# A change to a kernel

A Trainium2 kernel in Tile for eight cores. Each change is traced through the code before it is run; then its result is given, and at the end why.

## The inputs

From the reference program:

~~~python
kernel_name = 'mk_adj_preln_d1_adj_r2_a637f5'
_drawn_inputs = setup_float32
def setup_float32(seed: int=0):
    np.random.seed(seed)
    _w = jnp.asarray
    def _rec_inputs():
        import jax
        import jax.numpy as jnp
        _gk = jax.random.key(0)
        x = -0.0005207 + 1.001 * jax.random.normal(jax.random.fold_in(_gk, 1), (4096, 256), jnp.float32)
        _a = jax.random.bernoulli(jax.random.fold_in(_gk, 2), 0.00390625, (4096, 4096))
        _af = _a.astype(jnp.float32)
        adj = _af
        return (x, adj)
    x, adj = _rec_inputs()
    def _L0_gnn_setup():
        import jax, jax.numpy as jnp
        import numpy as np
        N = 2048
        INPUT_DIM = 256
        KEY_DIM = 64
        OUT_DIM = 256
        N_HEADS = 8
        IDENTITY_BIAS = 0.01
        MASK_VAL = 1e+16
        def _xavier(key, shape, gain=np.sqrt(2.0)):
            std = gain * np.sqrt(2.0 / (shape[-2] + shape[-1]))
            return jax.random.normal(key, shape, dtype=jnp.float32) * np.float32(std)
        key = jax.random.key(0)
        kx, ka, kk, kq, kv, ko = jax.random.split(key, 6)
        node_matrix = jax.random.normal(kx, (N, INPUT_DIM), dtype=jnp.float32)
        adjacency_matrix = jax.random.bernoulli(ka, 0.01, (N, N)).astype(jnp.float32)
        Wks = _xavier(kk, (N_HEADS, INPUT_DIM, KEY_DIM))
        Wqs = _xavier(kq, (N_HEADS, INPUT_DIM, KEY_DIM))
        Wvs = _xavier(kv, (N_HEADS, INPUT_DIM, KEY_DIM))
        Wo = _xavier(ko, (N_HEADS, KEY_DIM, OUT_DIM))
        return {'node_matrix': node_matrix, 'adjacency_matrix': adjacency_matrix, 'Wks': Wks, 'Wqs': Wqs, 'Wvs': Wvs, 'Wo': Wo}
    _L0_gnn_all = _L0_gnn_setup()
    _L0_gnn_in = {k: v for k, v in _L0_gnn_all.items() if k in ('Wks', 'Wqs', 'Wvs', 'Wo')}
    del _L0_gnn_all
    return {'x': x, 'adj': adj, 'L0_gnn_Wks': _L0_gnn_in['Wks'], 'L0_gnn_Wqs': _L0_gnn_in['Wqs'], 'L0_gnn_Wvs': _L0_gnn_in['Wvs'], 'L0_gnn_Wo': _L0_gnn_in['Wo']}
def setup_float32(seed=0):
    import zlib
    import numpy as np
    out = dict(_drawn_inputs(seed))
    spreads = {}
    factors = {}
    for name, (base, spread) in spreads.items():
        noise = np.random.default_rng([zlib.crc32(name.encode()), seed]).standard_normal(out[name].shape)
        drawn = base * np.exp(spread * noise) if base else spread * noise
        out[name] = jnp.asarray(drawn.astype(out[name].dtype))
    for name, factor in factors.items():
        out[name] = (out[name] * factor).astype(out[name].dtype)
    return out
def setup_inputs():
    return {k: jnp.asarray(v).astype(jnp.bfloat16) for k, v in setup_float32(0).items()}
~~~

## The kernel

This version passes the check below.

~~~python
import concourse.bass as bass
import concourse.tile as tile
from concourse import mybir
from concourse.masks import make_identity
BF = mybir.dt.bfloat16
F32 = mybir.dt.float32
ACTF = mybir.ActivationFunctionType
ALU = mybir.AluOpType
AX = mybir.AxisListType
H, D, KD, NQ, NK = 8, 256, 64, 512, 4096
NS = 8
EXP001 = 1.0100501670841680
def input_shard_spec():
    rows = (("core_a", "core_b", "hbm"), None)
    return {"x": rows, "adj": rows}
def kernel(tc, ins, outs):
    nc = tc.nc
    x, adj = ins["x"], ins["adj"]
    wk, wq, wv, wo = (ins["L0_gnn_" + n] for n in ("Wks", "Wqs", "Wvs", "Wo"))
    out = outs[0]
    groups = [list(range(8))]
    from contextlib import ExitStack
    with ExitStack() as ctx:
        const = ctx.enter_context(tc.tile_pool(name="const", bufs=1))
        work = ctx.enter_context(tc.tile_pool(name="work", bufs=2))
        stage = ctx.enter_context(tc.tile_pool(name="stage", bufs=4))
        ppool = ctx.enter_context(tc.tile_pool(name="p", bufs=4))
        spsum = ctx.enter_context(tc.tile_pool(name="s", bufs=2, space=bass.MemoryType.PSUM))
        opsum = ctx.enter_context(tc.tile_pool(name="o", bufs=2, space=bass.MemoryType.PSUM))
        x_sb = const.tile([128, 4, D], BF, name="x_sb")
        nc.sync.dma_start(out=x_sb[:], in_=x[:, :].rearrange("(t p) d -> p t d", p=128))
        wk_sb = const.tile([128, 2, H, KD], BF, name="wk_sb")
        wq_sb = const.tile([128, 2, H, KD], BF, name="wq_sb")
        wv_sb = const.tile([128, 2, H, KD], BF, name="wv_sb")
        for c in range(2):
            for w_sb, w, eng in ((wk_sb, wk, nc.scalar), (wv_sb, wv, nc.gpsimd), (wq_sb, wq, nc.scalar)):
                eng.dma_start(out=w_sb[:, c], in_=w[:, c * 128:(c + 1) * 128, :].rearrange("h p k -> p h k"))
        adjn = []
        for b in range(4):
            a = stage.tile([128, 4, 1024], BF, name=f"adjn{b}", tag="stage")
            nc.sync.dma_start(out=a[:], in_=adj[:, b * 1024:(b + 1) * 1024].rearrange("(t p) c -> p t c", p=128))
            adjn.append(a)
        wo_sb = const.tile([128, 4, D], BF, name="wo_sb")
        nc.gpsimd.dma_start(out=wo_sb[:], in_=wo[:, :, :].rearrange("(g h) k o -> (h k) g o", h=2))
        ident = const.tile([128, 128], BF, name="ident")
        make_identity(nc, ident[:])
        eye = const.tile([128, 128], F32, name="eye")
        nc.gpsimd.tensor_scalar(out=eye[:], in0=ident[:], scalar1=EXP001, scalar2=0.0, op0=ALU.mult, op1=ALU.add)
        onehot = const.tile([128, 16], F32, name="onehot")
        nc.gpsimd.memset(onehot[:], 0.0)
        nc.gpsimd.memset(onehot[:, 7:8], 1.0)
        mine = const.tile([128, NS], F32, name="mine")
        pid = nc.vector.partition_id()
        nc.vector.tensor_copy(out=mine[:], in_=onehot[:, bass.ds(7 - pid, NS)])
        stats = const.tile([128, 4, 6], F32, name="stats")
        mv = const.tile([128, 4, 2], F32, name="mv")
        rstd = const.tile([128, 4], F32, name="rstd")
        h_sb = const.tile([128, 4, D], BF, name="h_sb")
        epst = const.tile([128, 1], F32, name="epst")
        nc.vector.memset(epst[:], 1e-5)
        for t in range(4):
            nc.vector.bn_stats(out=stats[:, t], in_=x_sb[:, t])
            nc.vector.bn_aggr(out=mv[:, t], in_=stats[:, t])
        nc.scalar.activation(out=rstd[:], in_=mv[:, :, 1], func=ACTF.Sqrt, bias=epst[:])
        nc.vector.reciprocal(out=rstd[:], in_=rstd[:])
        hT = const.tile([128, 2, NQ], BF, name="hT")
        for t in range(4):
            nc.vector.tensor_scalar(out=h_sb[:, t], in0=x_sb[:, t], scalar1=mv[:, t, 0:1], scalar2=rstd[:, t:t + 1],
                                    op0=ALU.subtract, op1=ALU.mult)
        tp = spsum.tile([128, 2, NQ], BF, name="tp", tag="s")
        for c in range(2):
            for t in range(4):
                nc.tensor.transpose(tp[:, c, t * 128:(t + 1) * 128], h_sb[:, t, c * 128:(c + 1) * 128], ident[:])
        nc.vector.tensor_scalar_max(out=hT[:], in0=tp[:], scalar1=0.0)
        kv_loc = [const.tile([128, 1280], BF, name=f"kvl{g}") for g in range(4)]
        kv_all = [const.tile([128, NS, 1280], BF, name=f"kva{g}") for g in range(4)]
        qT = const.tile([128, H, NQ], BF, name="qT")
        for g in range(4):
            vv = kv_loc[g][:, 512:1280].rearrange("p (l s k) -> p l s k", l=4, s=3)
            nc.gpsimd.memset(vv[:, :, 1, :], 1.0)
        vps = [None] * 4
        def k_pair(g):
            ps = opsum.tile([128, 2, 256], F32, name="kps", tag="o")
            for hh in range(2):
                for par in range(2):
                    for c in range(2):
                        rhs = hT[:, c].rearrange("p (j r i) -> p r j i", j=2, r=2)[:, par]
                        nc.tensor.matmul(ps[par * 64:(par + 1) * 64, hh], lhsT=wk_sb[:, c, 2 * g + hh], rhs=rhs,
                                         start=(c == 0), stop=(c == 1))
            nc.vector.tensor_copy(out=kv_loc[g][:, 0:512], in_=ps[:].rearrange("p h k -> p (h k)"))
        def v_pair(g):
            ps = opsum.tile([128, 4, 128], F32, name="vps", tag="o")
            for l in range(4):
                for c in range(2):
                    nc.tensor.matmul(ps[:, l], lhsT=hT[:, c, l * 128:(l + 1) * 128],
                                     rhs=wv_sb[:, c, 2 * g:2 * g + 2].rearrange("p h k -> p (h k)"),
                                     start=(c == 0), stop=(c == 1))
            vv = kv_loc[g][:, 512:1280].rearrange("p (l s k) -> p l s k", l=4, s=3)
            for hh in range(2):
                nc.scalar.copy(out=vv[:, :, 2 * hh, :], in_=ps[:, :, hh * 64:(hh + 1) * 64])
        def q_head(h):
            ps = opsum.tile([128, NQ], F32, name="qps", tag="o")
            for par in range(2):
                for c in range(2):
                    nc.tensor.matmul(ps[par * 64:(par + 1) * 64], lhsT=wq_sb[:, c, h], rhs=hT[:, c],
                                     start=(c == 0), stop=(c == 1))
            nc.vector.tensor_scalar_mul(out=qT[:, h], in0=ps[:], scalar1=KD ** -0.5)
        with tc.collective(replica_groups=groups, shared_outs=[t[:] for t in kv_all], sems=4) as cc:
            for g in range(4):
                k_pair(g)
                v_pair(g)
                cc.remote_dma_broadcast_einops(kv_all[g][:], kv_loc[g][:], remote_sem=cc.sems[g],
                                               repeat="R p f -> S p R f")
                if g == 0:
                    q_head(0)
                    q_head(1)
            for g in range(4):
                cc.wait_inc(cc.sems[g], 16, acquire=[kv_all[g][:]])
        mT = [const.tile([128, 8, NQ], BF, name=f"mT{b}") for b in range(4)]
        for b in range(4):
            for half in range(2):
                s = b * 2 + half
                ps = spsum.tile([128, 4, NQ], BF, name="mps", tag="s")
                for l in range(4):
                    for t in range(4):
                        nc.tensor.transpose(ps[:, l, t * 128:(t + 1) * 128],
                                            adjn[b][:, t, (half * 4 + l) * 128:(half * 4 + l + 1) * 128], ident[:])
                dst = mT[b][:, half * 4:half * 4 + 4]
                if half == 0:
                    nc.scalar.copy(out=dst, in_=ps[:])
                else:
                    nc.vector.tensor_copy(out=dst, in_=ps[:])
                fl = dst.rearrange("p l q -> p (l q)")
                for l in range(4):
                    dg = dst[:, l, l * 128:(l + 1) * 128]
                    nc.vector.scalar_tensor_tensor(out=dg, in0=eye[:], scalar=mine[:, s:s + 1], in1=dg,
                                                   op0=ALU.mult, op1=ALU.max)
        for h in range(2, H):
            q_head(h)
        chunks = [(i, min(i + 3, 32)) for i in range(0, 32, 3)]
        units = [(h, a, b) for h in range(H) for a, b in chunks]
        on = [const.tile([128, NQ], BF, name=f"on{g}") for g in range(4)]
        acc = const.tile([128, 4, D], F32, name="acc")
        fin = const.tile([128, 4, D], BF, name="fin")
        o_ps = {}
        s_of, p_of = {}, {}
        def qk(u):
            h, a, b = u
            ps = spsum.tile([128, 3, NQ], F32, name="sps", tag="s")
            for i, kt in enumerate(range(a, b)):
                s, l = divmod(kt, 4)
                par, j = l % 2, l // 2
                col = (h % 2) * 256 + j * 128
                nc.tensor.matmul(ps[:, i], lhsT=kv_all[h // 2][par * 64:(par + 1) * 64, s, col:col + 128],
                                 rhs=qT[par * 64:(par + 1) * 64, h], start=True, stop=True)
            s_of[u] = ps
        def ex(u):
            h, a, b = u
            n = b - a
            p = ppool.tile([128, 3, NQ], BF, name="pt", tag="p")
            nc.scalar.activation(out=p[:, :n], in_=s_of.pop(u)[:, :n], func=ACTF.Exp)
            kt = a
            while kt < b:
                e = min(b, (kt // 8 + 1) * 8)
                nc.vector.tensor_tensor(out=p[:, kt - a:e - a], in0=p[:, kt - a:e - a],
                                        in1=mT[kt // 8][:, kt % 8:kt % 8 + e - kt], op=ALU.mult)
                kt = e
            p_of[u] = p
        def pv(u):
            h, a, b = u
            if a == 0:
                o_ps[h] = [opsum.tile([128, NQ], F32, name=f"ops{i}", tag="o") for i in range(2)]
            p = p_of.pop(u)
            for i, kt in enumerate(range(a, b)):
                s, l = divmod(kt, 4)
                col = 512 + l * 192 + (h % 2) * 64
                for half in range(2):
                    r = slice(half * 64, half * 64 + 64)
                    nc.tensor.matmul(o_ps[h][half][:], lhsT=kv_all[h // 2][r, s, col:col + 128], rhs=p[r, i],
                                     start=(kt == 0), stop=(kt == 31))
            if b == 32:
                norm(h)
        def norm(h):
            lo, hi = o_ps.pop(h)
            t = work.tile([128, NQ], F32, name="osum")
            nc.vector.tensor_copy(out=t[:], in_=lo[:])
            nc.vector.tensor_add(out=t[:], in0=t[:], in1=hi[:])
            vo, so = (0, 64) if h % 2 == 0 else (64, 0)
            rc = work.tile([128, NQ], F32, name="rc")
            nc.vector.reciprocal(out=rc[vo:vo + 64], in_=t[so:so + 64])
            nc.vector.tensor_mul(out=on[h // 2][vo:vo + 64], in0=t[vo:vo + 64], in1=rc[vo:vo + 64])
            if h == 5:
                proj(0, 3, x_sb, acc)
            if h == 7:
                proj(3, 4, acc, fin)
        def proj(g0, g1, base, dst):
            ps = spsum.tile([128, 4, D], F32, name="prj", tag="s")
            for t in range(4):
                for g in range(g0, g1):
                    nc.tensor.matmul(ps[:, t], lhsT=on[g][:, t * 128:(t + 1) * 128], rhs=wo_sb[:, g],
                                     start=(g == g0), stop=(g == g1 - 1))
            nc.vector.tensor_add(out=dst[:], in0=ps[:], in1=base[:])
        LEAD = 2
        for i, u in enumerate(units):
            qk(u)
            ex(u)
            if i >= LEAD:
                pv(units[i - LEAD])
        for u in units[-LEAD:]:
            pv(u)
        every = [stage.tile([128, NS, 2 * D], BF, name=f"every{i}", tag="stage") for i in range(2)]
        ov = out[:, :].rearrange("(r t p) d -> p r t d", r=8, p=128)
        with tc.collective(replica_groups=groups, shared_outs=[e[:] for e in every], sems=2) as cc:
            for i in range(2):
                cc.remote_dma_broadcast_einops(every[i][:], fin[:, 2 * i:2 * i + 2].rearrange("p t d -> p (t d)"),
                                               remote_sem=cc.sems[i], repeat="R p f -> S p R f")
            for i in range(2):
                cc.wait_inc(cc.sems[i], 16, acquire=[every[i][:]])
        for i in range(2):
            for t in range(2):
                (nc.sync if t == 0 else nc.scalar).dma_start(
                    out=ov[:, :, 2 * i + t], in_=every[i][:, :, t * D:(t + 1) * D])
~~~

## The check

Each version is built for the chip and then run in the instruction-level simulator with its race detector on. The run must end, and the outputs must be finite and agree with the reference within bounds. A version can fail by a data race, a semaphore race, a deadlock, NaN or inf, wrong values, a read of memory that it has not written, or a refusal by the build. The simulator fills memory that was never written with NaN and refuses most reads of bytes that still belong to an earlier tile. Tile gives a tile its slot at its first write; tiles of one tag take their slots in the order in which the code first writes them, while other ready work may be reordered; a deadlock over slots is found when the kernel is built.

## Change 1, to the kernel above

~~~diff
--- before.py
+++ after.py
@@ -1,3 +1,4 @@
+from contextlib import ExitStack
 import concourse.bass as bass
 import concourse.tile as tile
 from concourse import mybir
@@ -9,214 +10,283 @@
 AX = mybir.AxisListType
 H, D, KD, NQ, NK = 8, 256, 64, 512, 4096
 NS = 8
+VW = 129
 EXP001 = 1.0100501670841680
+PBUFS = 9
 def input_shard_spec():
     rows = (("core_a", "core_b", "hbm"), None)
     return {"x": rows, "adj": rows}
 def kernel(tc, ins, outs):
+    with ExitStack() as ctx:
+        body(tc, ins, outs, ctx)
+def body(tc, ins, outs, ctx):
     nc = tc.nc
     x, adj = ins["x"], ins["adj"]
     wk, wq, wv, wo = (ins["L0_gnn_" + n] for n in ("Wks", "Wqs", "Wvs", "Wo"))
     out = outs[0]
     groups = [list(range(8))]
-    from contextlib import ExitStack
-    with ExitStack() as ctx:
-        const = ctx.enter_context(tc.tile_pool(name="const", bufs=1))
-        work = ctx.enter_context(tc.tile_pool(name="work", bufs=2))
-        stage = ctx.enter_context(tc.tile_pool(name="stage", bufs=4))
-        ppool = ctx.enter_context(tc.tile_pool(name="p", bufs=4))
-        spsum = ctx.enter_context(tc.tile_pool(name="s", bufs=2, space=bass.MemoryType.PSUM))
-        opsum = ctx.enter_context(tc.tile_pool(name="o", bufs=2, space=bass.MemoryType.PSUM))
-        x_sb = const.tile([128, 4, D], BF, name="x_sb")
-        nc.sync.dma_start(out=x_sb[:], in_=x[:, :].rearrange("(t p) d -> p t d", p=128))
-        wk_sb = const.tile([128, 2, H, KD], BF, name="wk_sb")
-        wq_sb = const.tile([128, 2, H, KD], BF, name="wq_sb")
-        wv_sb = const.tile([128, 2, H, KD], BF, name="wv_sb")
-        for c in range(2):
-            for w_sb, w, eng in ((wk_sb, wk, nc.scalar), (wv_sb, wv, nc.gpsimd), (wq_sb, wq, nc.scalar)):
-                eng.dma_start(out=w_sb[:, c], in_=w[:, c * 128:(c + 1) * 128, :].rearrange("h p k -> p h k"))
-        adjn = []
-        for b in range(4):
-            a = stage.tile([128, 4, 1024], BF, name=f"adjn{b}", tag="stage")
-            nc.sync.dma_start(out=a[:], in_=adj[:, b * 1024:(b + 1) * 1024].rearrange("(t p) c -> p t c", p=128))
-            adjn.append(a)
-        wo_sb = const.tile([128, 4, D], BF, name="wo_sb")
-        nc.gpsimd.dma_start(out=wo_sb[:], in_=wo[:, :, :].rearrange("(g h) k o -> (h k) g o", h=2))
-        ident = const.tile([128, 128], BF, name="ident")
-        make_identity(nc, ident[:])
-        eye = const.tile([128, 128], F32, name="eye")
-        nc.gpsimd.tensor_scalar(out=eye[:], in0=ident[:], scalar1=EXP001, scalar2=0.0, op0=ALU.mult, op1=ALU.add)
-        onehot = const.tile([128, 16], F32, name="onehot")
-        nc.gpsimd.memset(onehot[:], 0.0)
-        nc.gpsimd.memset(onehot[:, 7:8], 1.0)
-        mine = const.tile([128, NS], F32, name="mine")
-        pid = nc.vector.partition_id()
-        nc.vector.tensor_copy(out=mine[:], in_=onehot[:, bass.ds(7 - pid, NS)])
-        stats = const.tile([128, 4, 6], F32, name="stats")
-        mv = const.tile([128, 4, 2], F32, name="mv")
-        rstd = const.tile([128, 4], F32, name="rstd")
-        h_sb = const.tile([128, 4, D], BF, name="h_sb")
-        epst = const.tile([128, 1], F32, name="epst")
-        nc.vector.memset(epst[:], 1e-5)
-        for t in range(4):
-            nc.vector.bn_stats(out=stats[:, t], in_=x_sb[:, t])
-            nc.vector.bn_aggr(out=mv[:, t], in_=stats[:, t])
-        nc.scalar.activation(out=rstd[:], in_=mv[:, :, 1], func=ACTF.Sqrt, bias=epst[:])
-        nc.vector.reciprocal(out=rstd[:], in_=rstd[:])
-        hT = const.tile([128, 2, NQ], BF, name="hT")
-        for t in range(4):
+    const = ctx.enter_context(tc.tile_pool(name="const", bufs=1))
+    work = ctx.enter_context(tc.tile_pool(name="work", bufs=2))
+    stage = ctx.enter_context(tc.tile_pool(name="stage", bufs=6))
+    ppool = ctx.enter_context(tc.tile_pool(name="p", bufs=PBUFS))
+    spsum = ctx.enter_context(tc.tile_pool(name="s", bufs=2, space=bass.MemoryType.PSUM))
+    opsum = ctx.enter_context(tc.tile_pool(name="o", bufs=2, space=bass.MemoryType.PSUM))
+    ctx.enter_context(tc.manual_schedule())
+    def after(a, b, reason):
+        tc.add_manual_dep(a.ins, b.ins.name,
+                          mybir.DependencyInfo(mybir.DependencyClass.Sync, mybir.DependencyReason.DATA),
+                          reason=reason)
+    x_sb = const.tile([128, 4, D], BF, name="x_sb")
+    nc.sync.dma_start(out=x_sb[:], in_=x[:, :].rearrange("(t p) d -> p t d", p=128))
+    wk_sb = const.tile([128, H, 2, KD], BF, name="wk_sb")
+    wq_sb = const.tile([128, H, 2, KD], BF, name="wq_sb")
+    wv_sb = const.tile([128, H, 2, KD], BF, name="wv_sb")
+    for w_sb, w in ((wk_sb, wk), (wv_sb, wv), (wq_sb, wq)):
+        nc.sync.dma_start(out=w_sb[:].rearrange("p h c k -> p h (c k)"),
+                          in_=w[:, :, :].rearrange("h (p c) k -> p h (c k)", c=2))
+    adjn, adj_dma = [], []
+    def load_adj(b):
+        a = stage.tile([128, 4, NQ], BF, name=f"adjn{b}", tag="stage")
+        adj_dma.append(nc.sync.dma_start(
+            out=a[:], in_=adj[:, b * NQ:(b + 1) * NQ].rearrange("(t p) c -> p t c", p=128)))
+        adjn.append(a)
+    load_adj(0)
+    load_adj(1)
+    epst = const.tile([128, 1], F32, name="epst")
+    nc.vector.memset(epst[:], 1e-5)
+    warm = const.tile([128, 1], F32, name="warm")
+    nc.scalar.activation(out=warm[:], in_=epst[:], func=ACTF.Sqrt)
+    ident = const.tile([128, 128], BF, name="ident")
+    make_identity(nc, ident[:])
+    eye = const.tile([128, 128], BF, name="eye")
+    nc.gpsimd.tensor_scalar(out=eye[:], in0=ident[:], scalar1=EXP001, scalar2=0.0, op0=ALU.mult, op1=ALU.add)
+    onehot = const.tile([128, 16], F32, name="onehot")
+    nc.gpsimd.memset(onehot[:], 0.0)
+    nc.gpsimd.memset(onehot[:, 7:8], 1.0)
+    mine = const.tile([128, NS], F32, name="mine")
+    pid = nc.vector.partition_id()
+    nc.vector.tensor_copy(out=mine[:], in_=onehot[:, bass.ds(7 - pid, NS)])
+    k_loc = [const.tile([128, 512], BF, name=f"kl{g}") for g in range(4)]
+    v_loc = [const.tile([128, 4, VW], BF, name=f"vl{g}") for g in range(4)]
+    k_all = [const.tile([128, NS, 512], BF, name=f"ka{g}") for g in range(4)]
+    v_all = [const.tile([128, NS, 4 * VW], BF, name=f"va{g}") for g in range(4)]
+    for g in range(4):
+        nc.gpsimd.memset(v_loc[g][:, :, 64:65], 1.0)
+    stats = const.tile([128, 4, 6], F32, name="stats")
+    mv = const.tile([128, 4, 2], F32, name="mv")
+    rstd = const.tile([128, 4], F32, name="rstd")
+    nmr = const.tile([128, 4], F32, name="nmr")
+    h_sb = const.tile([128, 4, D], BF, name="h_sb")
+    for t in range(4):
+        nc.vector.bn_stats(out=stats[:, t], in_=x_sb[:, t])
+    for t in range(4):
+        nc.vector.bn_aggr(out=mv[:, t], in_=stats[:, t])
+    nc.scalar.activation(out=rstd[:], in_=mv[:, :, 1], func=ACTF.Sqrt, bias=epst[:])
+    nc.vector.reciprocal(out=rstd[:], in_=rstd[:])
+    nc.vector.scalar_tensor_tensor(out=nmr[:], in0=mv[:, :, 0], scalar=-1.0, in1=rstd[:], op0=ALU.mult, op1=ALU.mult)
+    hT = const.tile([128, 2, NQ], BF, name="hT")
+    tp = spsum.tile([128, 2, NQ], BF, name="tp", tag="s")
+    for t in (0, 2, 1, 3):
+        if t < 2:
             nc.vector.tensor_scalar(out=h_sb[:, t], in0=x_sb[:, t], scalar1=mv[:, t, 0:1], scalar2=rstd[:, t:t + 1],
                                     op0=ALU.subtract, op1=ALU.mult)
-        tp = spsum.tile([128, 2, NQ], BF, name="tp", tag="s")
+        else:
+            nc.scalar.activation(out=h_sb[:, t], in_=x_sb[:, t], func=ACTF.Identity, scale=rstd[:, t:t + 1],
+                                 bias=nmr[:, t:t + 1])
+        hv = h_sb[:, t].rearrange("p (d c) -> p c d", c=2)
         for c in range(2):
+            nc.tensor.transpose(tp[:, c, t * 128:(t + 1) * 128], hv[:, c], ident[:])
+    nc.vector.tensor_scalar_max(out=hT[:, 0], in0=tp[:, 0], scalar1=0.0)
+    nc.scalar.activation(out=hT[:, 1], in_=tp[:, 1], func=ACTF.Relu)
+    nc.scalar.activation(out=warm[:], in_=epst[:], func=ACTF.Exp)
+    qT = const.tile([128, H, NQ], BF, name="qT")
+    def copy(eng, out, in_):
+        return nc.scalar.copy(out=out, in_=in_) if eng is nc.scalar else eng.tensor_copy(out=out, in_=in_)
+    def k_pair(g, eng):
+        ps = opsum.tile([128, 2, 256], F32, name="kps", tag="o")
+        for hh in range(2):
+            for c in range(2):
+                for par in range(2):
+                    rhs = hT[:, c].rearrange("p (j r i) -> p r j i", j=2, r=2)[:, par]
+                    nc.tensor.matmul(ps[par * 64:(par + 1) * 64, hh], lhsT=wk_sb[:, 2 * g + hh, c], rhs=rhs,
+                                     start=(c == 0), stop=(c == 1))
+        return copy(eng, k_loc[g][:], ps[:].rearrange("p h k -> p (h k)"))
+    def v_pair(g, eng):
+        ps = opsum.tile([128, 4, 2, 64], F32, name="vps", tag="o")
+        for l in range(4):
+            for c in range(2):
+                nc.tensor.matmul(ps[:, l], lhsT=hT[:, c, l * 128:(l + 1) * 128],
+                                 rhs=wv_sb[:, 2 * g:2 * g + 2, c], start=(c == 0), stop=(c == 1))
+        o = v_loc[g][:]
+        copy(eng, o[:, :, 0:64], ps[:, :, 0])
+        return copy(eng, o[:, :, 65:129], ps[:, :, 1])
+    def q_head(h, eng):
+        ps = opsum.tile([128, NQ], F32, name="qps", tag="o")
+        for c in range(2):
+            for par in range(2):
+                nc.tensor.matmul(ps[par * 64:(par + 1) * 64], lhsT=wq_sb[:, h, c], rhs=hT[:, c],
+                                 start=(c == 0), stop=(c == 1))
+        if eng is nc.scalar:
+            nc.scalar.mul(out=qT[:, h], in_=ps[:], mul=KD ** -0.5)
+        else:
+            nc.vector.tensor_scalar_mul(out=qT[:, h], in0=ps[:], scalar1=KD ** -0.5)
+    mT = const.tile([128, 32 * NQ + NQ], BF, name="mT")
+    def mask(s):
+        ps = spsum.tile([128, 4, NQ], BF, name="mps", tag="s")
+        for l in range(4):
             for t in range(4):
-                nc.tensor.transpose(tp[:, c, t * 128:(t + 1) * 128], h_sb[:, t, c * 128:(c + 1) * 128], ident[:])
-        nc.vector.tensor_scalar_max(out=hT[:], in0=tp[:], scalar1=0.0)
-        kv_loc = [const.tile([128, 1280], BF, name=f"kvl{g}") for g in range(4)]
-        kv_all = [const.tile([128, NS, 1280], BF, name=f"kva{g}") for g in range(4)]
-        qT = const.tile([128, H, NQ], BF, name="qT")
-        for g in range(4):
-            vv = kv_loc[g][:, 512:1280].rearrange("p (l s k) -> p l s k", l=4, s=3)
-            nc.gpsimd.memset(vv[:, :, 1, :], 1.0)
-        vps = [None] * 4
-        def k_pair(g):
-            ps = opsum.tile([128, 2, 256], F32, name="kps", tag="o")
-            for hh in range(2):
-                for par in range(2):
-                    for c in range(2):
-                        rhs = hT[:, c].rearrange("p (j r i) -> p r j i", j=2, r=2)[:, par]
-                        nc.tensor.matmul(ps[par * 64:(par + 1) * 64, hh], lhsT=wk_sb[:, c, 2 * g + hh], rhs=rhs,
-                                         start=(c == 0), stop=(c == 1))
-            nc.vector.tensor_copy(out=kv_loc[g][:, 0:512], in_=ps[:].rearrange("p h k -> p (h k)"))
-        def v_pair(g):
-            ps = opsum.tile([128, 4, 128], F32, name="vps", tag="o")
-            for l in range(4):
-                for c in range(2):
-                    nc.tensor.matmul(ps[:, l], lhsT=hT[:, c, l * 128:(l + 1) * 128],
-                                     rhs=wv_sb[:, c, 2 * g:2 * g + 2].rearrange("p h k -> p (h k)"),
-                                     start=(c == 0), stop=(c == 1))
-            vv = kv_loc[g][:, 512:1280].rearrange("p (l s k) -> p l s k", l=4, s=3)
-            for hh in range(2):
-                nc.scalar.copy(out=vv[:, :, 2 * hh, :], in_=ps[:, :, hh * 64:(hh + 1) * 64])
-        def q_head(h):
-            ps = opsum.tile([128, NQ], F32, name="qps", tag="o")
-            for par in range(2):
-                for c in range(2):
-                    nc.tensor.matmul(ps[par * 64:(par + 1) * 64], lhsT=wq_sb[:, c, h], rhs=hT[:, c],
-                                     start=(c == 0), stop=(c == 1))
-            nc.vector.tensor_scalar_mul(out=qT[:, h], in0=ps[:], scalar1=KD ** -0.5)
-        with tc.collective(replica_groups=groups, shared_outs=[t[:] for t in kv_all], sems=4) as cc:
-            for g in range(4):
-                k_pair(g)
-                v_pair(g)
-                cc.remote_dma_broadcast_einops(kv_all[g][:], kv_loc[g][:], remote_sem=cc.sems[g],
-                                               repeat="R p f -> S p R f")
-                if g == 0:
-                    q_head(0)
-                    q_head(1)
-            for g in range(4):
-                cc.wait_inc(cc.sems[g], 16, acquire=[kv_all[g][:]])
-        mT = [const.tile([128, 8, NQ], BF, name=f"mT{b}") for b in range(4)]
-        for b in range(4):
-            for half in range(2):
-                s = b * 2 + half
-                ps = spsum.tile([128, 4, NQ], BF, name="mps", tag="s")
-                for l in range(4):
-                    for t in range(4):
-                        nc.tensor.transpose(ps[:, l, t * 128:(t + 1) * 128],
-                                            adjn[b][:, t, (half * 4 + l) * 128:(half * 4 + l + 1) * 128], ident[:])
-                dst = mT[b][:, half * 4:half * 4 + 4]
-                if half == 0:
-                    nc.scalar.copy(out=dst, in_=ps[:])
-                else:
-                    nc.vector.tensor_copy(out=dst, in_=ps[:])
-                fl = dst.rearrange("p l q -> p (l q)")
-                for l in range(4):
-                    dg = dst[:, l, l * 128:(l + 1) * 128]
-                    nc.vector.scalar_tensor_tensor(out=dg, in0=eye[:], scalar=mine[:, s:s + 1], in1=dg,
-                                                   op0=ALU.mult, op1=ALU.max)
-        for h in range(2, H):
-            q_head(h)
-        chunks = [(i, min(i + 3, 32)) for i in range(0, 32, 3)]
-        units = [(h, a, b) for h in range(H) for a, b in chunks]
-        on = [const.tile([128, NQ], BF, name=f"on{g}") for g in range(4)]
-        acc = const.tile([128, 4, D], F32, name="acc")
-        fin = const.tile([128, 4, D], BF, name="fin")
-        o_ps = {}
-        s_of, p_of = {}, {}
-        def qk(u):
-            h, a, b = u
-            ps = spsum.tile([128, 3, NQ], F32, name="sps", tag="s")
-            for i, kt in enumerate(range(a, b)):
-                s, l = divmod(kt, 4)
-                par, j = l % 2, l // 2
-                col = (h % 2) * 256 + j * 128
-                nc.tensor.matmul(ps[:, i], lhsT=kv_all[h // 2][par * 64:(par + 1) * 64, s, col:col + 128],
-                                 rhs=qT[par * 64:(par + 1) * 64, h], start=True, stop=True)
-            s_of[u] = ps
-        def ex(u):
-            h, a, b = u
-            n = b - a
-            p = ppool.tile([128, 3, NQ], BF, name="pt", tag="p")
-            nc.scalar.activation(out=p[:, :n], in_=s_of.pop(u)[:, :n], func=ACTF.Exp)
-            kt = a
-            while kt < b:
-                e = min(b, (kt // 8 + 1) * 8)
-                nc.vector.tensor_tensor(out=p[:, kt - a:e - a], in0=p[:, kt - a:e - a],
-                                        in1=mT[kt // 8][:, kt % 8:kt % 8 + e - kt], op=ALU.mult)
-                kt = e
-            p_of[u] = p
-        def pv(u):
-            h, a, b = u
-            if a == 0:
-                o_ps[h] = [opsum.tile([128, NQ], F32, name=f"ops{i}", tag="o") for i in range(2)]
-            p = p_of.pop(u)
-            for i, kt in enumerate(range(a, b)):
-                s, l = divmod(kt, 4)
-                col = 512 + l * 192 + (h % 2) * 64
-                for half in range(2):
-                    r = slice(half * 64, half * 64 + 64)
-                    nc.tensor.matmul(o_ps[h][half][:], lhsT=kv_all[h // 2][r, s, col:col + 128], rhs=p[r, i],
-                                     start=(kt == 0), stop=(kt == 31))
-            if b == 32:
-                norm(h)
-        def norm(h):
-            lo, hi = o_ps.pop(h)
-            t = work.tile([128, NQ], F32, name="osum")
-            nc.vector.tensor_copy(out=t[:], in_=lo[:])
-            nc.vector.tensor_add(out=t[:], in0=t[:], in1=hi[:])
-            vo, so = (0, 64) if h % 2 == 0 else (64, 0)
-            rc = work.tile([128, NQ], F32, name="rc")
-            nc.vector.reciprocal(out=rc[vo:vo + 64], in_=t[so:so + 64])
-            nc.vector.tensor_mul(out=on[h // 2][vo:vo + 64], in0=t[vo:vo + 64], in1=rc[vo:vo + 64])
-            if h == 5:
-                proj(0, 3, x_sb, acc)
-            if h == 7:
-                proj(3, 4, acc, fin)
-        def proj(g0, g1, base, dst):
-            ps = spsum.tile([128, 4, D], F32, name="prj", tag="s")
-            for t in range(4):
-                for g in range(g0, g1):
-                    nc.tensor.matmul(ps[:, t], lhsT=on[g][:, t * 128:(t + 1) * 128], rhs=wo_sb[:, g],
-                                     start=(g == g0), stop=(g == g1 - 1))
-            nc.vector.tensor_add(out=dst[:], in0=ps[:], in1=base[:])
-        LEAD = 2
-        for i, u in enumerate(units):
-            qk(u)
-            ex(u)
-            if i >= LEAD:
-                pv(units[i - LEAD])
-        for u in units[-LEAD:]:
+                nc.tensor.transpose(ps[:, l, t * 128:(t + 1) * 128],
+                                    adjn[s][:, t, l * 128:(l + 1) * 128], ident[:])
+        nc.vector.tensor_copy(out=mT[:, s * 2048:(s + 1) * 2048], in_=ps[:].rearrange("p l q -> p (l q)"))
+        dg = mT[:, s * 2048:s * 2048 + 2560].rearrange("p (l q) -> p l q", l=4)[:, :, 0:128]
+        nc.vector.scalar_tensor_tensor(out=dg, in0=eye[:].unsqueeze(1).broadcast_to([128, 4, 128]),
+                                       scalar=mine[:, s:s + 1], in1=dg, op0=ALU.mult, op1=ALU.max)
+    def send(dst, src, sem):
+        n = cc.remote_dma_broadcast_einops(dst[:], src, remote_sem=cc.sems[sem], repeat="R p f -> S p R f")
+        cc.wait_inc(cc.sems[sem], n, acquire=[dst[:]])
+        return cc.last_trigger
+    def send_k(g):
+        return send(k_all[g], k_loc[g][:], g)
+    def send_v(g):
+        return send(v_all[g], v_loc[g][:].rearrange("p l k -> p (l k)"), 4 + g)
+    wo_sb = const.tile([128, 4, D], BF, name="wo_sb")
+    cctx = tc.collective(replica_groups=groups, shared_outs=[t[:] for t in k_all + v_all], sems=8)
+    cc = cctx.__enter__()
+    k_pair(0, nc.vector)
+    t0 = send_k(0)
+    v_pair(0, nc.scalar)
+    send_v(0)
+    for b in range(2, 8):
+        load_adj(b)
+        after(adj_dma[b], t0, "queue behind the first exchange")
+    nc.sync.dma_start(out=wo_sb[:], in_=wo[:, :, :].rearrange("(g h) k o -> (h k) g o", h=2))
+    q_head(0, nc.vector)
+    q_head(1, nc.scalar)
+    mask(0)
+    k_pair(1, nc.scalar)
+    v_pair(1, nc.scalar)
+    mask(1)
+    k_pair(2, nc.scalar)
+    v_pair(2, nc.scalar)
+    k_pair(3, nc.scalar)
+    v_pair(3, nc.scalar)
+    for h in range(2, H):
+        q_head(h, nc.scalar if h < 4 else nc.vector)
+    units = [(h, a, min(a + 3, 32), 0, 4) for h in range(H - 1) for a in range(0, 32, 3)]
+    units += [(H - 1, a, min(a + 12, 32), t, t + 1) for t in range(4) for a in range(0, 32, 12)]
+    onat = [const.tile([128, 4, 128], BF, name=f"onat{g}") for g in range(4)]
+    on = [const.tile([128, NQ], BF, name=f"on{g}") for g in range(4)]
+    acc = const.tile([128, 4, D], F32, name="acc")
+    fin = const.tile([128, 4, D], BF, name="fin")
+    o_ps, s_of, p_of = {}, {}, {}
+    def qk(u):
+        h, a, b, t0, t1 = u
+        g, w = h // 2, (t1 - t0) * 128
+        ps = spsum.tile([128, 1536], F32, name="sps", tag="s")
+        for i, kt in enumerate(range(a, b)):
+            s, l = divmod(kt, 4)
+            par, j = l % 2, l // 2
+            r = slice(par * 64, par * 64 + 64)
+            c0 = (h % 2) * 256 + j * 128
+            nc.tensor.matmul(ps[:, i * w:(i + 1) * w], lhsT=k_all[g][r, s, c0:c0 + 128],
+                             rhs=qT[r, h, t0 * 128:t1 * 128], start=True, stop=True)
+        s_of[u] = ps
+    def ex(u):
+        h, a, b, t0, t1 = u
+        n = (b - a) * (t1 - t0) * 128
+        p = ppool.tile([128, 1536], BF, name="pt", tag="p")
+        nc.scalar.activation(out=p[:, :n], in_=s_of.pop(u)[:, :n], func=ACTF.Exp)
+        p_of[u] = p
+    def mul(u, eng):
+        h, a, b, t0, t1 = u
+        w = (t1 - t0) * 128
+        pf = p_of[u][:, :(b - a) * w]
+        m = mT[:, a * NQ:b * NQ]
+        if w < NQ:
+            pf = pf.rearrange("p (k q) -> p k q", q=w)
+            m = m.rearrange("p (k q) -> p k q", q=NQ)[:, :, t0 * 128:t1 * 128]
+        eng.tensor_tensor(out=pf, in0=pf, in1=m, op=ALU.mult)
+    def pv(u):
+        h, a, b, t0, t1 = u
+        g, w = h // 2, (t1 - t0) * 128
+        if a == 0:
+            o_ps[h, t0] = opsum.tile([128, NQ], F32, name="ops", tag="o")
+        o = o_ps[h, t0]
+        p = p_of.pop(u)
+        for i, kt in enumerate(range(a, b)):
+            s, l = divmod(kt, 4)
+            c0 = l * VW + (h % 2) * 64
+            for t in range(t1 - t0):
+                nc.tensor.matmul(o[:, t * 65:t * 65 + 65], lhsT=p[:, i * w + t * 128:i * w + t * 128 + 128],
+                                 rhs=v_all[g][:, s, c0:c0 + 65], start=(kt == 0 and t == 0), stop=(kt == 31 and t == t1 - t0 - 1))
+        if b == 32:
+            norm(h, t0, t1)
+    def norm(h, t0, t1):
+        n = t1 - t0
+        o = o_ps[h, t0][:, :n * 65].rearrange("p (t k) -> p t k", k=65)
+        sc, vc = (64, 0) if h % 2 == 0 else (0, 1)
+        rc = work.tile([128, 4], F32, name="rc")
+        nc.vector.reciprocal(out=rc[:, :n], in_=o[:, :, sc])
+        nc.vector.tensor_tensor(out=onat[h // 2][:, t0:t1, (h % 2) * 64:(h % 2) * 64 + 64], in0=o[:, :, vc:vc + 64],
+                                in1=rc[:, :n].unsqueeze(2).broadcast_to([128, n, 64]), op=ALU.mult)
+    def flip(h, t0, t1):
+        g, n = h // 2, t1 - t0
+        ps = o_ps[h, t0][:].bitcast(BF)
+        for t in range(t0, t1):
+            nc.tensor.transpose(ps[:, (t - t0) * 128:(t - t0 + 1) * 128], onat[g][:, t], ident[:])
+        nc.vector.tensor_copy(out=on[g][:, t0 * 128:t1 * 128], in_=ps[:, :n * 128])
+    def proj(g0, g1, t0, t1, key, base, dst):
+        n = t1 - t0
+        ps = o_ps[key][:].rearrange("p (t d) -> p t d", d=D)[:, 2 - n:]
+        for t in range(t0, t1):
+            for g in range(g0, g1):
+                nc.tensor.matmul(ps[:, t - t0], lhsT=on[g][:, t * 128:(t + 1) * 128], rhs=wo_sb[:, g],
+                                 start=(g == g0), stop=(g == g1 - 1))
+        nc.vector.tensor_add(out=dst[:, t0:t1], in0=ps, in1=base[:, t0:t1])
+    extra = {}
+    def at(i, f, *a):
+        extra.setdefault(i, []).append((f, a))
+    for s in range(2, 8):
+        at((s - 2) * 1 + 1, mask, s)
+    for g in range(1, 4):
+        at(11 * (g - 1) + 2, send_k, g)
+        at(11 * (g - 1) + 2, send_v, g)
+    N = len(units)
+    im = ip = 0
+    for i in range(N + 12):
+        if i < N:
+            if i == 0:
+                qk(units[0])
+            if i + 1 < N:
+                qk(units[i + 1])
+            ex(units[i])
+        for f, a in extra.get(i, []):
+            f(*a)
+        mlag, plag = (2, 6) if i < 11 else (0, 5) if i < 22 else (0, 3)
+        while im <= min(i - mlag, N - 1):
+            mul(units[im], nc.gpsimd if im % 7 == 3 and im < N - 6 else nc.vector)
+            im += 1
+        while ip <= min(i - plag, N - 1):
+            u = units[ip]
             pv(u)
-        every = [stage.tile([128, NS, 2 * D], BF, name=f"every{i}", tag="stage") for i in range(2)]
-        ov = out[:, :].rearrange("(r t p) d -> p r t d", r=8, p=128)
-        with tc.collective(replica_groups=groups, shared_outs=[e[:] for e in every], sems=2) as cc:
-            for i in range(2):
-                cc.remote_dma_broadcast_einops(every[i][:], fin[:, 2 * i:2 * i + 2].rearrange("p t d -> p (t d)"),
-                                               remote_sem=cc.sems[i], repeat="R p f -> S p R f")
-            for i in range(2):
-                cc.wait_inc(cc.sems[i], 16, acquire=[every[i][:]])
-        for i in range(2):
-            for t in range(2):
-                (nc.sync if t == 0 else nc.scalar).dma_start(
-                    out=ov[:, :, 2 * i + t], in_=every[i][:, :, t * D:(t + 1) * D])
+            if u[2] == 32:
+                h, _, _, q0, q1 = u
+                if h == 7:
+                    at(i + 1, flip, h, q0, q1)
+                    at(i + 1, proj, 3, 4, q0, q1, (h, q0), acc, fin)
+                elif h % 2 == 1:
+                    at(i + 2, flip, h, 0, 4)
+                if h == 5:
+                    at(i + 4, proj, 0, 3, 0, 2, (5, 0), x_sb, acc)
+                    at(i + 6, proj, 0, 3, 2, 4, (5, 0), x_sb, acc)
+            ip += 1
+    cctx.__exit__(None, None, None)
+    every = [stage.tile([128, NS, D], BF, name=f"every{i}", tag="stage") for i in range(4)]
+    ov = out[:, :].rearrange("(r t p) d -> p r t d", r=8, p=128)
+    with tc.collective(replica_groups=groups, shared_outs=[e[:] for e in every], sems=4) as cc:
+        for t in range(4):
+            cc.remote_dma_broadcast_einops(every[t][:], fin[:, t], remote_sem=cc.sems[t], repeat="R p f -> S p R f")
+        for t in range(4):
+            cc.wait_inc(cc.sems[t], 16, acquire=[every[t][:]])
+    for t in range(4):
+        nc.sync.dma_start(out=ov[:, :, t], in_=every[t][:])
~~~

### Trace

**Step 1. Hunks in order.**
- Head: `VW = 129`, `PBUFS = 9`. Pools: `stage` bufs 4 to 6, `p` bufs 4 to 9. `manual_schedule()` is entered, and a helper `after` adds manual dependencies.
- Weights take the layout `[128, H, 2, KD]` with input row = 2p + c. Adjacency becomes eight `[128, 4, 512]` tiles, tag "stage". `eye` becomes bf16.
- `kv_loc`/`kv_all` split into `k_loc`, `v_loc`, `k_all`, `v_all`, with one ones column per key tile.
- LayerNorm is split over two engines; the transposes take stride-2 columns.
- `mT` becomes one tile of 33·512 columns; `mask(s)` handles one shard.
- Eight semaphores in one long collective, with sends inside the unit loop.
- Units: heads 0..6 in 3-key-tile units, head 7 in 12-key-tile units of 128 queries. `qk`, `ex`, `mul`, `pv`, `norm`, `flip`, `proj` are rewritten; `flip` and `proj` reuse the `o_ps` banks.
- Output: four exchanges through `every[0..3]`.

**Step 2. Space.** Per partition in bytes: x 2048, three weights 6144, `ident`+`eye` 512, `k_loc` 4096, `v_loc` 4128, `k_all` 32768, `v_all` 33024, `h_sb`+`hT` 4096, `qT` 8192, `mT` 33792, `wo_sb` 2048, `onat`+`on` 8192, `acc` 4096, `fin` 2048, stage 6·4096 = 24576, p 9·3072 = 27648. The sum is 197408 plus a few hundred. The usable space is about 208 KiB, so it fits. PSUM: "s" 2 × 3 banks, "o" 2 × 1 bank, 8 in all.

**Step 3. Does the row permutation agree on both operands?** The weights use `"h (p c) k -> p h (c k)"`, so partition p, index c is row 2p+c. `hv = ...rearrange("p (d c) -> p c d", c=2)` puts column 2d+c on partition d after the transpose. The same row is contracted on both sides, so the sums agree.

**Step 4. Accumulation flags in the projections.** In `k_pair` the order is hh, c, par. At c=0, par 0 clears quadrants 0-1 and par 1 clears quadrants 2-3; at c=1 each adds. The hh=1 start clears bits of the finished hh=0 only. `q_head` has the same shape. `v_pair` finishes each l before the next start. All contract over 128 rows.

**Step 5. V columns.** `v_loc` per l: 0..63 the even head, 64 ones, 65..128 the odd head; every column is written. In `pv`, `c0 = l * VW + (h % 2) * 64` with 65 columns gives (v, 1) for even and (1, v) for odd heads. `sc, vc = (64, 0)` or `(0, 1)` matches.

**Step 6. Does `start=(kt == 0 and t == 0)` lose t=1..3?** The t=0 start clears the bits of the whole bank on all quadrants. At kt=0 the t=1..3 columns (65..259) find clear bits and overwrite; later ones add. This is the first idiom that the Trainium skill's PSUM page allows for groups sharing a bank in disjoint columns. `norm` reads only n·65 columns.

**Step 7. Mask bounds and order.** `dg` for s=7 starts at 14336 and spans 2560, ending at 16896 = 33·512. The step is 640 = 512+128, so l=3 ends at 2048 inside the shard; the pad is never read. `mask(s)` runs at i = s−1. `mul` of unit u runs at u+2 while i < 11 and needs s up to (3u+2)//4: u=2 needs mask(2), issued at i=1, and u=10 needs mask(7), issued at i=6. At i=11 the lag drops to 0, after all the masks.

**Step 8. Slots of "s", "p" and "o".** At i=1 `qk(units[2])` takes the slot freed by ex(0); after ex(1), `mask(2)` takes the other. At i=2 `qk(units[3])` takes the slot freed by mask(2)'s vector copy, already issued. `p` holds at most about 7 of 9. For "o", (5,0) is used until its i+6 projection; head 7's first `pv` comes 12 units after head 5's last. (7,0) gets `flip` and `proj` at i+1, and (7,2) is first written at i+4. The last `proj` runs at N+3, inside `range(N + 12)`.

**Step 9. Stage slots.** Eight `adjn` tiles have six slots. `load_adj(6)` is written before `mask(0)`, whose transposes free slot 0. On engine queues this resolves: the sync queue waits, while PE's `q_head` and `mask(0)` need only loads 0 and 1. Whether `manual_schedule` keeps order per engine or globally is not visible; a global order would make this a slot deadlock. It stays a secondary risk.

**Step 10. `flip` and `proj` in the `o_ps` bank.** For head 5, `flip` writes 512 bf16 = the first 1 KiB after `norm` read the bank; `proj` with n=2 comes later and covers both halves. For head 7, `flip` uses the first 256 bytes and `proj` the second half. Each goes through the same tile, so writes and reads are ordered. Contraction is over 128 rows there, so only one row tile is involved.

**Step 11. Score banks, ordinary units.** `w` = 512, so i = 0, 1, 2 fill banks 0, 1, 2 of the slot. kt=0 contracts partitions 0..63 (par 0), kt=1 partitions 64..127 (par 1), kt=2 par 0. Different row tiles land in different banks.

**Step 12. Score banks, head 7.** A first trip is (7, 0, 12, 0, 1): `w = 128`, and `ps[:, i * w:(i + 1) * w]` puts kt=0..3 at columns 0..511, all in bank 0. `par` = l % 2 = 0, 1, 0, 1, so `lhsT=k_all[g][r, s, c0:c0 + 128]` alternates rows 0..63 and 64..127. All outputs span 128 partitions. A middle trip, a=12 at t=2, has the same pattern; the last, a=24, fills banks 0 and 1 with four each.

Is anything between kt=0 and kt=1? Both are adjacent TensorE instructions with only queue order. The Trainium skill's PSUM page says that different row tiles may not access one PSUM bank at the same time, that software must keep them apart, and that two such writes raise the collision error, with 128 columns well above its four-column mark. Its TensorE page says that matmuls in distinct row groups run concurrently, starting about 4 ns apart. PE finishing in program order does not separate the writes. The earlier `pv`, with its `lo` and `hi` tiles for the two row halves, kept them in two banks; the new head-7 `qk` does not.

**Step 13. Remaining places.** `send` at i = 2, 13, 24 for g = 1..3 precedes the first use of `k_all[g]` at units 22, 44, 66. Semaphores g and 4+g each have one send and one wait. The gpsimd `mul` touches SBUF only. `wo_sb` is loaded long before head 5. The insides of `cc.last_trigger` and `cc.wait_inc` are not shown.

**Step 14. Weighing.** The arithmetic, masks and accumulation close. The leading fault is step 12: row tiles 0 and 64 write one bank with no wait between, in every head-7 unit. The slot order of step 9 is a possible build deadlock, but only under an unseen rule. The forecast is a PSUM bank conflict; the main doubt is whether the detector models conflicts between two TensorE writes.

Verdict before the run: it fails with a data race (chance of passing: 40 in 100).

### Result

The version failed with a data race.

~~~text
concourse.bass_interp.WorkerRaceCondition: Worker process crashed during simulation: 1 (exit code 1), 2 (exit code 1), 3 (exit code 1), 4 (exit code 1), 5 (exit code 1), 6 (exit code 1), 7 (exit code 1), 8 (exit code 1)
Worker 1 raised bass_rust.PsumBankConflict: PSUM bank conflict (core 0): PE WRITE(sps_1961) and the earlier PE WRITE(sps_1961) both use PSUM bank 0, partitions 0-31, and nothing orders them: the earlier instruction is PE instruction #2666 and engine PE is only synchronized with PE instructions through #2600. PSUM collision: two Tensor Engine matmuls from different row tiles (stationary operands at SBUF partitions 0 and 64, tiling mode 64x128) write the same PSUM bank quadrant (partitions 0-127 and 0-127) without ordering. The PE array runs different row tiles of one tiling mode concurrently; o [cut]
Prior Instruction I-1962 :  PE Matmult wait:S[Activation_88]>=96 out=[dt.float32@sps_1961_set:[[1536, 128], [1, 128]]] in=[dt.bfloat16@qT_197_set+3584:[[4096, 64], [1, 128]], dt.bfloat16@ka3_155_set+256:[[4096, 64], [1, 128]]] start_tensor_calc=True stop_tensor_calc=True tile_size=(64, 128) tile_position=(0, 0) ldweights=False  layer=timed_kernel
Current Instruction I-1963 :  PE Matmult out=[dt.float32@sps_1961_set+128:[[1536, 128], [1, 128]]] in=[dt.bfloat16@qT_197_set+265728:[[4096, 64], [1, 128]], dt.bfloat16@ka3_155_set+262400:[[4096, 64], [1, 128]]] start_tensor_calc=True stop_tensor_calc=True tile_size=(64, 128) tile_position=(64, 0) ldweights=False  layer=timed_kernel
Prior Instruction Traceback:
File "kernel.py", line 21, in kernel
body(tc, ins, outs, ctx)
File "kernel.py", line 261, in body
qk(units[i + 1])
File "kernel.py", line 191, in qk
nc.tensor.matmul(ps[:, i * w:(i + 1) * w], lhsT=k_all[g][r, s, c0:c0 + 128],
~~~

## Trying a fix

Step 12 found this fault: I-1962 and I-1963 are kt=0 and kt=1 of unit (7, 0, 12, 0, 1), at columns 0 and 128 of sps_1961 in bank 0, tile_position (0, 0) and (64, 0). Each row tile needs its own bank, so eight key tiles per unit.

~~~diff
--- before.py
+++ after.py
@@ -174,5 +174,5 @@
         q_head(h, nc.scalar if h < 4 else nc.vector)
     units = [(h, a, min(a + 3, 32), 0, 4) for h in range(H - 1) for a in range(0, 32, 3)]
-    units += [(H - 1, a, min(a + 12, 32), t, t + 1) for t in range(4) for a in range(0, 32, 12)]
+    units += [(H - 1, a, a + 8, t, t + 1) for t in range(4) for a in range(0, 32, 8)]
     onat = [const.tile([128, 4, 128], BF, name=f"onat{g}") for g in range(4)]
     on = [const.tile([128, NQ], BF, name=f"on{g}") for g in range(4)]
@@ -189,5 +189,6 @@
             r = slice(par * 64, par * 64 + 64)
             c0 = (h % 2) * 256 + j * 128
-            nc.tensor.matmul(ps[:, i * w:(i + 1) * w], lhsT=k_all[g][r, s, c0:c0 + 128],
+            pc = (i % 2 * 4 + i // 2 if w < NQ else i) * w
+            nc.tensor.matmul(ps[:, pc:pc + w], lhsT=k_all[g][r, s, c0:c0 + 128],
                              rhs=qT[r, h, t0 * 128:t1 * 128], start=True, stop=True)
         s_of[u] = ps
@@ -204,7 +205,10 @@
         m = mT[:, a * NQ:b * NQ]
         if w < NQ:
-            pf = pf.rearrange("p (k q) -> p k q", q=w)
-            m = m.rearrange("p (k q) -> p k q", q=NQ)[:, :, t0 * 128:t1 * 128]
-        eng.tensor_tensor(out=pf, in0=pf, in1=m, op=ALU.mult)
+            pf = pf.rearrange("p (r k q) -> p r k q", r=2, q=w)
+            m = m.rearrange("p (k r q) -> p r k q", r=2, q=NQ)
+            for r in range(2):
+                eng.tensor_tensor(out=pf[:, r], in0=pf[:, r], in1=m[:, r, :, t0 * 128:t1 * 128], op=ALU.mult)
+        else:
+            eng.tensor_tensor(out=pf, in0=pf, in1=m, op=ALU.mult)
     def pv(u):
         h, a, b, t0, t1 = u
@@ -217,6 +221,7 @@
             s, l = divmod(kt, 4)
             c0 = l * VW + (h % 2) * 64
+            pc = (i % 2 * 4 + i // 2 if w < NQ else i) * w
             for t in range(t1 - t0):
-                nc.tensor.matmul(o[:, t * 65:t * 65 + 65], lhsT=p[:, i * w + t * 128:i * w + t * 128 + 128],
+                nc.tensor.matmul(o[:, t * 65:t * 65 + 65], lhsT=p[:, pc + t * 128:pc + t * 128 + 128],
                                  rhs=v_all[g][:, s, c0:c0 + 65], start=(kt == 0 and t == 0), stop=(kt == 31 and t == t1 - t0 - 1))
         if b == 32:
~~~

Even key tiles fill columns 0 to 511 and odd ones 512 to 1023, one row tile per bank; `mul` and `pv` follow that order. Head 7 now has 16 units, so N is 93. The last `pv` falls at i = 95 and its `flip` and `proj` at 96, within `range(N + 12)`. Tile sizes stay the same. The remaining risk is a fault in the output exchange or the values, which the first failure would have hidden. Chance of passing: 84 in 100.

The patched version passed the check.

The run confirms that the bank conflict is gone and the values agree; the patched version was not run on a chip. The patch cures the fault: even and odd key tiles fill separate banks. It gives up the twelve-key-tile units: head 7 has 16 units instead of 12, two multiplies in each, and leaves the slot's third bank unused. Twelve consecutive key tiles are six even and six odd, and the slot's three banks hold four each, so one bank would still mix the row tiles. "Each row tile needs its own bank" is stricter than the rule: a wait between the two row tiles' writes to that bank would also do.

## Why change 1 failed

The rule is in the message and in the Trainium skill's PSUM page: different row tiles of one tiling mode may not write one bank quadrant together, and queue order does not separate them. Heads 0 to 6 give each key tile its own 512-column bank, as the passing kernel's `qk` did for every head; that protected the alternating rows. The chip would be harmed: that page reports measured error 1004 at four or more fp32 columns, and these matmuls have 128.

The trace in hindsight. The forecast was right, and step 12 decided it. The space sum of step 2 recounts to 197408, and the send trips 2, 13, 24 and the end at N+3 also hold. One expression is false: step 7's "needs s up to (3u+2)//4" gives 8 at u=10, while that unit ends at key tile 31, shard 7; the mask(7) it then names is right. The result settles step 14's doubt whether the detector sees two TensorE writes. Step 9's slot question rested on unseen scheduling: the build got through, and the patched version keeps those `load_adj` lines and passes. The unseen insides of `cc.last_trigger` stayed an open remark in step 13.

To carry over. When a change narrows a matmul's output so that several fit in one PSUM bank, list for each bank and each 32-partition quadrant of the output the partitions where the stationary operands start; if matmuls of one tiling mode with fewer than 128 contraction rows start at different row tiles there, queue order does not keep their writes apart.
